# A change to a kernel

A Trainium2 kernel in raw Bass. Each change is traced through the code before it is run; then its result is given, and at the end why.

## The inputs

From the reference program:

~~~python
kernel_name = 'mk_conv_preact_d2_conv_nchw32_r4_d6d470'
~~~

The reference program's inputs, by name, type and shape:

~~~text
x: float32 [8, 32, 64, 64]
L0_conv_W_ih_f: float32 [64, 32]
L0_conv_W_hh_f: float32 [64, 16]
L0_conv_b_ih_f: float32 [64]
L0_conv_b_hh_f: float32 [64]
L0_conv_W_ih_b: float32 [64, 32]
L0_conv_W_hh_b: float32 [64, 16]
L0_conv_b_ih_b: float32 [64]
L0_conv_b_hh_b: float32 [64]
L0_conv_W_lin: float32 [32, 32]
L0_conv_b_lin: float32 [32]
L1_conv_conv_w: float32 [32, 32, 3, 3]
L1_conv_conv_b: float32 [32]
L1_conv_offx_dw_w: float32 [32, 1, 3, 3]
L1_conv_offx_dw_b: float32 [32]
L1_conv_offx_bn_g: float32 [32]
L1_conv_offx_bn_b: float32 [32]
L1_conv_offx_pw_w: float32 [9, 32, 1, 1]
L1_conv_offx_pw_b: float32 [9]
L1_conv_offy_dw_w: float32 [32, 1, 3, 3]
L1_conv_offy_dw_b: float32 [32]
L1_conv_offy_bn_g: float32 [32]
L1_conv_offy_bn_b: float32 [32]
L1_conv_offy_pw_w: float32 [9, 32, 1, 1]
L1_conv_offy_pw_b: float32 [9]
L1_conv_dscx_w: float32 [32, 32, 9]
L1_conv_dscy_w: float32 [32, 32, 9]
L1_conv_fus_w: float32 [32, 96, 1, 1]
L1_conv_fus_bn_g: float32 [32]
L1_conv_fus_bn_b: float32 [32]
~~~

## The kernel

This version passes the check below. Parts that the changes do not touch are left out, as marked.

~~~python
import concourse.bass as bass
from concourse import mybir
from contextlib import ExitStack
F32 = mybir.dt.float32
BF16 = mybir.dt.bfloat16
P = 128
Q = 4
C = 32
S = 64
PIX = S * S
L = 2 * PIX
HID = 16
K = 9
SEQ = 2 * S
DQ = Q * HID
GROUP = 4
NG = S // GROUP
ROWS = 8
CH = ROWS * S
NCH = L // CH
PAD = S + 2
PARTS = 3
ONE_ROW = 3 * C + PARTS * K
NROW = ONE_ROW + 2
HROWS = ROWS // 2
SL = HROWS * S
NSEL = Q * 4 + 2
GN_EPS = 1e-5
BN_EPS = 1e-5
GN1, GN2, BN, BNF = range(4)
(V_BLIN, V_CONVB, V_FG, V_FB, V_G1, V_G2) = range(6)
V_DWB, V_BNG, V_BNB, V_PWB = 6, 8, 10, 12
NVEC = 14
def build(nc, x, wx, whh, wlin, gate_bias, gate_ind, cw, fus, dsc, dwd, pw, dm, vec, avg, sel, pos, out):
    ACT = mybir.ActivationFunctionType
    ALU = mybir.AluOpType
    AX = mybir.AxisListType
    ds = bass.ds
    ctx = ExitStack()
    with ctx:
        def sb(name, shape, dt=F32):
            return ctx.enter_context(nc.sbuf_tensor(name, shape, dt))
        def sem(name):
            return ctx.enter_context(nc.semaphore(name))
        xs = sb("xs", [P, L])
        img = sb("img", [P, 2 * PAD * PAD])
# ... lines 47 to 50 left out
        vecs = sb("vecs", [P, NVEC])
        avgs = sb("avgs", [P, 3, P])
# ... lines 53 to 55 left out
        stats = sb("stats", [P, NCH, 6])
        small = sb("small", [P, 41])
        mv = small[:, 0:4].rearrange("p (n a) -> p n a", a=2)
        nt = small[:, 4:20].rearrange("p (a n) -> p a n", n=2)
        coef = small[:, 20:40].rearrange("p (i a n) -> p i a n", a=2, n=2)
        cbias = small[:, 40:41]
        psum = ctx.enter_context(nc.psum_tensor("psum", [P, 8 * CH], F32))
        ps = [psum[:, i * CH:(i + 1) * CH] for i in range(8)]
        xv = xs[:, :].rearrange("p (b f t) -> p b f t", b=2, f=S)
        xg = img[:, 0:L].rearrange("p (b f t) -> p b f t", b=2, f=S)
        pad = img[:, :].rearrange("p (b h w) -> p b h w", b=2, h=PAD)
        acc = seq[:, 0:L]
# ... lines 68 to 70 left out
        def region(n):
            nonlocal o
            o += n
            return wide[:, o - n:o]
# ... lines 75 to 93 left out
        h_x = wide[:, 0:L]
        h_y = wide[:, L:2 * L]
        hxv = h_x.rearrange("p (b h w) -> p b h w", b=2, h=S)
        hyt = h_y.rearrange("p (b w h) -> p b w h", b=2, w=S)
        def hy_chunk(n, rows=slice(0, P)):
            r0 = n % (NCH // 2) * ROWS
            return hyt[rows, n // (NCH // 2), :, r0:r0 + ROWS]
# ... lines 101 to 116 left out
        stats_hy = of[:, L // 2 + 2 * K * C:L // 2 + 2 * K * C + NCH * 6].rearrange("p (n s) -> p n s", s=6)
# ... lines 118 to 120 left out
        mean_in = sem("mean_in"); mean_out = sem("mean_out"); dev_in = sem("dev_in")
        var_out = sem("var_out"); sqrt_in = sem("sqrt_in"); sqrt_out = sem("sqrt_out")
        norm_done = sem("norm_done"); link = sem("link")
        xg_ready = sem("xg_ready"); x1_act = sem("x1_act"); gb_ready = sem("gb_ready"); gb_zero = sem("gb_zero"); halved = sem("halved")
        gates_ready = [sem(f"gates_ready{b}") for b in range(2)]
        sig_ready = [sem(f"sig_ready{b}") for b in range(2)]
        prod_ready = [sem(f"prod_ready{b}") for b in range(2)]
        c_ready = [sem(f"c_ready{b}") for b in range(2)]
        tc_ready = [sem(f"tc_ready{b}") for b in range(2)]
        h_ready = [sem(f"h_ready{b}") for b in range(2)]
        xst_ready = sem("xst_ready"); x_used = sem("x_used")
        hf_stored = sem("hf_stored"); h_stored = sem("h_stored"); h_last = sem("h_last")
        pool_turn = sem("pool_turn")
        lin_ready = sem("lin_ready"); x1_ready = sem("x1_ready")
        fuse_mm = sem("fuse_mm"); zeroed = sem("zeroed"); fuse_ev = sem("fuse_ev"); pool_chain = sem("pool_chain")
        pad_zero = sem("pad_zero"); pad_ready = [sem(f"pad_ready{b}") for b in range(2)]
        conv_mm = sem("conv_mm"); conv_ev = sem("conv_ev"); hx_mm = sem("hx_mm"); hx_ev = sem("hx_ev")
        hy_mm = sem("hy_mm"); hy_ev = sem("hy_ev")
        relu_x = sem("relu_x"); relu_y = sem("relu_y")
        off_mm, part1, rest1, part2, rest2, part3 = ([sem(f"{n}{a}") for a in "xy"]
                                                     for n in ("off_mm", "part1", "rest1", "part2", "rest2", "part3"))
        y8_zero = sem("y8_zero"); y8_half = sem("y8_half"); y8_read = sem("y8_read"); v8_ready = sem("v8_ready")
        xc_ready = sem("xc_ready"); oc_ready = sem("oc_ready"); d_ready = sem("d_ready"); d_read = sem("d_read"); v_ready = sem("v_ready")
        y_ready = sem("y_ready"); y_read = sem("y_read"); y8_ready = sem("y8_ready")
        out_ready = sem("out_ready"); out_read = sem("out_read"); fin_relu = sem("fin_relu"); fin_ready = sem("fin_ready")
        def pad_rows(b, row, dy, dx, n):
            return pad[:, b, ds(row + dy, n), dx:dx + S]
        def stream_gates(b, j):
            c0 = (4 * (j // GROUP) + 2 * b) * CH
            return psum[:, c0:c0 + 2 * CH].rearrange("p (g f t) -> p g f t", g=4, f=GROUP)[:, :, j % GROUP]
        UNROLL = 2 * GROUP
        HATS = 9
        def hat_tile(par, i):
            return v8[:, par, :, :] if i == 8 else vt[:, par, i // 2, 2 * (i % 2):2 * (i % 2) + 2, :]
        USES, Y8_USE = 10, 0
        def use_bank(par, u):
            return ps[(0, 2, 1)[u % 3] if par == 0 else (2, 0, 1)[u % 3]]
        def use_free(par, u):
            return (-2, 0, -1)[u] if u < 3 else u - 2
        def hat_use(i):
            return i if i < Y8_USE else i + 1
        Y_BANK, O_BANK = (3, 4, 5, 6), 7
        PAIRS = 5
        NORM_BANK = 7
        PLACES = {0: 0, 2: 1, 1: 2}
        TURN = (0, 2, 1)
        CONV_ROUNDS, made = [], [0, 0, 0]
        for m in range(3 * NCH // 4):
            kinds = (0, 2, 1, TURN[m % 3])
            CONV_ROUNDS.append([])
            for j in kinds:
                CONV_ROUNDS[m].append((j, made[j]))
                made[j] += 1
        X_PLACE = {n: i for jobs in CONV_ROUNDS for i, (j, n) in enumerate(jobs) if j == 1}
        def conv_bank(m, i):
            return ps[4 * (m % 2) + i]
        ROUNDS = 4
        RC = NCH // ROUNDS
        FUSED_AT = K * C
        BY_ACT = tuple(range(1, NCH, 3))
        def by_act(n):
            return sum(1 for m in BY_ACT if m <= n)
        def by_dve(n):
            return n + 1 - by_act(n)
        block = ctx.enter_context(nc.Block())
        def load_x(queue, n, qs):
            b, rows = n // 2, slice((n % 2) * S // 2, (n % 2 + 1) * S // 2)
            for q in qs:
                queue.dma_start(xv[C * q:C * q + C, b, rows], x[2 * q + b, :, rows, :]).then_inc(x_in[n], 16)
        def store_out(queue, c, qs, landed):
            b, h0 = c // 4, 16 * (c % 4)
            for q in qs:
                queue.dma_start(out[2 * q + b, :, h0:h0 + 16, :],
                                fin.rearrange("p (b h w) -> p b h w", b=2, h=S)[C * q:C * q + C, b, h0:h0 + 16]
                                ).then_inc(landed, 16)
        @block.sync
        def _(sp):
            for n in range(4):
                load_x(sp, n, (0, 1))
            sp.dma_start(wx_s, wx).then_inc(lstm_in, 16)
            sp.dma_start(whh_s, whh).then_inc(lstm_in, 16)
            sp.dma_start(wlin_s, wlin).then_inc(lstm_in, 16)
            sp.wait_ge(lin_ready, NCH)
            sp.dma_start(dmask, dm.bitcast(BF16)).then_inc(dmask_in, 16)
            sp.wait_ge(conv_ev, NCH)
            sp.wait_ge(norm_done, BN + 1)
            for a in range(2):
                sp.dma_start(ob[a][ONE_ROW + 1:ONE_ROW + 2, :], pos.bitcast(BF16)).then_inc(pos_in, 16)
            for c in range(8):
                sp.wait_ge(fin_ready, c + 1)
                store_out(sp, c, (0, 1), stored)
            sp.wait_ge(stored, 16 * 8 * 2)
        @block.gpsimd
        def _(pool):
            chain = [0]
            def step(ins):
                chain[0] += 1
                ins.then_inc(pool_chain, 1)
                pool.wait_ge(pool_chain, chain[0])
# ... lines 220 to 224 left out
            nc.gpsimd.nop().then_inc(h_stored, 2)
            def stage_x(rows, rows_b, par):
                nc.gpsimd.tensor_copy(xst[:, par, 0].rearrange("p f (b t) -> p f b t", b=2),
                                      xg[:, :, rows, :].rearrange("p b f t -> p f b t"))
                nc.gpsimd.tensor_copy(xst[:, par, 1, ::-1].rearrange("p f (b t) -> p f b t", b=2),
                                      xg[:, :, rows_b, :].rearrange("p b f t -> p f b t")).then_inc(xst_ready, 1)
            def store_h(rows, rows_b, par, count, stores, staged):
                for b in range(2):
                    pool.wait_ge(h_ready[b], count)
                pool.wait_ge(xst_ready, staged)
                pool.sem_inc(pool_turn, 1)
                tile = hst[:, par * GROUP:(par + 1) * GROUP]
                nc.gpsimd.tensor_copy(hall[0:DQ, rows].rearrange("p f b t -> p f (b t)"), tile[0:DQ]).then_inc(hf_stored, 1)
                pool.wait_ge(hf_stored, stores)
                pool.sem_inc(pool_turn, 1)
                nc.gpsimd.tensor_copy(hall[DQ:P, rows_b].rearrange("p f b t -> p f (b t)"), tile[DQ:P, ::-1]
                                      ).then_inc(h_stored, 1)
            def halve(w, by):
                return nc.gpsimd.tensor_scalar(w, w, by, 1.0, ALU.mult, ALU.mult)
# ... lines 244 to 263 left out
            pool.wait_ge(x_used, NG)
            nc.gpsimd.memset(pad[:, :, 0:PAD:PAD - 1, :], 0.0).then_inc(pad_zero, 1)
            nc.gpsimd.memset(pad[:, :, 1:1 + S, 0:PAD:PAD - 1], 0.0).then_inc(pad_zero, 1)
            for a in range(2):
                pool.wait_ge(off_mm[a], 2 * ROUNDS)
            def last_hat(par):
                nc.gpsimd.tensor_scalar(v8[:, par], v8[:, par], 1.0, 1.0, ALU.min, ALU.subtract).then_inc(v8_ready, 1)
            def chunk(a, b, r, g, fresh):
                for par in range(2):
# ... lines 273 to 278 left out
                    if not fresh:
                        pool.wait_ge(d_read, r * (2 * USES) + (2 * USES * g + USES * par - USES))
                    nc.gpsimd.tensor_copy(xc[:, par, :].rearrange("p (r n) -> p r n", r=HROWS), src).then_inc(xc_ready, 1)
                    if not fresh:
                        last_hat(par)
# ... lines 284 to 304 left out
        def _(act):
            for n in range(4):
                load_x(act, n, (2, 3))
            act.dma_start(vecs[:, :], vec).then_inc(misc_in, 16)
            act.dma_start(avgs[:, :, :], avg).then_inc(misc_in, 16)
            act.dma_start(gb_f, gate_bias).then_inc(lstm_in, 16)
            act.wait_ge(gb_zero, 1)
            act.dma_start(gi_b[0:12, :], gate_ind.bitcast(BF16)).then_inc(lstm_in, 16)
            def norm_sqrt(i, n):
                act.wait_ge(sqrt_in, i + 1)
                nc.scalar.activation(nt[:, 3, 0:n], nt[:, 2, 0:n], ACT.Sqrt).then_inc(sqrt_out, 1)
            norm_sqrt(GN1, 2)
            act.wait_ge(norm_done, GN1 + 1)
            nc.scalar.activation(xg[:, 1], xv[:, 1], ACT.Identity, bias=coef[:, GN1, 1, 1:2],
                                 scale=coef[:, GN1, 0, 1:2]).then_inc(xg_ready, 1)
            act.dma_start(dsc_s, dsc).then_inc(conv_in, 16)
            act.dma_start(f23_s[:, 0:3, :], fus[1]).then_inc(conv_in, 16)
            act.dma_start(cw_s, cw).then_inc(conv_in, 16)
            act.dma_start(fus_s, fus[0]).then_inc(conv_in, 16)
            act.dma_start(pws[:, :, :], pw).then_inc(conv_in, 16)
            act.dma_start(dwd_s, dwd).then_inc(conv_in, 16)
            act.dma_start(sels[:, :, :], sel.bitcast(BF16)).then_inc(conv_in, 16)
            def gate_functions(b, j, count):
                act.wait_ge(gates_ready[b], count)
                nc.scalar.activation(cells[:, b, 0:4, :], stream_gates(b, j), ACT.Tanh).then_inc(sig_ready[b], 1)
            def cell_tanh(b, count):
                act.wait_ge(c_ready[b], count)
                nc.scalar.activation(tc_[:, b], cells[:, b, 4, :], ACT.Tanh, scale=0.5).then_inc(tc_ready[b], 1)
            def act_step(j, count):
                for b in range(2):
                    gate_functions(b, j, count)
                    cell_tanh(b, count)
            for st in range(S):
                act_step(st % UNROLL, st + 1)
            for n in BY_ACT:
                act.wait_ge(lin_ready, n + 1)
                nc.scalar.activation(xv[:, :, 4 * n:4 * n + 4, :].rearrange("p b f t -> p f b t"),
                                     ps[4 + n % 3][:, :].rearrange("p (f b t) -> p f b t", f=4, b=2), ACT.Identity,
                                     bias=vecs[:, V_BLIN:V_BLIN + 1]).then_inc(x1_act, 1)
            for a in range(2):
                act.wait_ge(fuse_mm, a + 1)
                nc.scalar.activation(wc[:, a, :], ps[a][:, 0:K * C], ACT.Copy, scale=-1.0).then_inc(fuse_ev, 1)
            for n in range(3):
                m = min(4, K - 4 * n) * P
                at = FUSED_AT if n == 2 else 0
                last = nc.scalar.activation(of[:, K * P + 4 * P * n:K * P + 4 * P * n + m], ps[(2, 3, 0)[n]][:, at:at + m], ACT.Copy)
            nc.scalar.activation(cbias, ps[1][:, K * C:K * C + 1], ACT.Copy).then_inc(fuse_ev, 1)
            norm_sqrt(GN2, 2)
            act.wait_ge(norm_done, GN2 + 1)
            act.wait_ge(pad_zero, 2)
            nc.scalar.activation(pad[:, 1, 1:1 + S, 1:1 + S], xv[:, 1], ACT.Identity, bias=coef[:, GN2, 1, 1:2],
                                 scale=coef[:, GN2, 0, 1:2]).then_inc(pad_ready[1], 1)
            for m, jobs in enumerate(CONV_ROUNDS):
                for i, (j, n) in enumerate(jobs):
                    if j == 1:
                        continue
                    made_by, done = (conv_mm, conv_ev) if j == 0 else (hy_mm, hy_ev)
                    bias = cbias if j == 0 else vecs[:, V_DWB + 1:V_DWB + 2]
                    def evacuate(own, at):
                        src = conv_bank(m, i)[at, :]
                        if j == 2:
                            to, src = hy_chunk(n, own), src.rearrange("p (h w) -> p w h", h=ROWS)
                        else:
                            to = acc[own, n * CH:(n + 1) * CH]
                        return nc.scalar.activation(to, src, ACT.Identity, bias=bias[at, 0:1])
                    act.wait_ge(made_by, n + 1)
                    if i == PLACES[j]:
                        last = evacuate(slice(0, P), slice(0, P))
                    else:
                        for q in range(Q):
                            at, own = C * ((q + i) % Q), C * ((q + PLACES[j]) % Q)
                            last = evacuate(slice(own, own + C), slice(at, at + C))
                    last.then_inc(done, 1)
            norm_sqrt(BN, 2)
            def relu_y_round(rd):
                v = h_y[:, rd * RC * CH:(rd + 1) * RC * CH]
                nc.scalar.activation(v, v, ACT.Relu, bias=coef[:, BN, 1, 1:2], scale=coef[:, BN, 0, 1:2]
                                     ).then_inc(relu_y, 1)
            def parts_x(rd):
                for ready, done in ((off_mm[0], part1[0]), (rest1[0], part2[0]), (rest2[0], part3[0])):
                    for n in range(2):
                        act.wait_ge(ready, 2 * rd + n + 1)
                        nc.scalar.activation(ob[0][0:ONE_ROW + 1, (RC * rd + 2 * n) * CH:(RC * rd + 2 * n + 2) * CH],
                                             psum[0:ONE_ROW + 1, 2 * n * CH:(2 * n + 2) * CH], ACT.Identity,
                                             bias=vecs[0:ONE_ROW + 1, V_PWB:V_PWB + 1]).then_inc(done, 1)
                    if done is part1[0] and rd + 1 < ROUNDS:
                        relu_y_round(rd + 1)
            act.wait_ge(norm_done, BN + 1)
            relu_y_round(0)
            for rd in range(ROUNDS):
                parts_x(rd)
            act.wait_ge(y8_zero, 1)
            with act.Fori(0, 2 * NCH) as g:
                for par in range(2):
                    act.wait_ge(y8_ready, g * 2 + (par + 1))
                    nc.scalar.activation(y8[0:S, par, :, 0:Q:2, :], use_bank(par, Y8_USE)[0:S, 0:2 * HROWS * C].rearrange(
                        "p (r q m) -> p r q m", r=HROWS, q=2), ACT.Copy).then_inc(d_read, 1)
                    for i in range(HATS):
                        act.wait_ge(d_ready, g * (2 * HATS) + (par * HATS + i + 1))
                        nc.scalar.activation(hat_tile(par, i), use_bank(par, hat_use(i)).rearrange("p (q n) -> p q n", q=2),
                                             ACT.Abs).then_inc(d_read, 1)
            norm_sqrt(BNF, 1)
            act.wait_ge(norm_done, BNF + 1)
            for c in range(8):
                v = ds(c * (L // 8), L // 8)
                nc.scalar.activation(fin[:, v], acc[:, v], ACT.Relu, bias=coef[:, BNF, 1, 0:1],
                                     scale=coef[:, BNF, 0, 0:1]).then_inc(fin_relu, 1)
        @block.vector
        def _(dve):
            chain = [0]
            def step(ins):
                chain[0] += 1
                ins.then_inc(link, 1)
                dve.wait_ge(link, chain[0])
            def norm(i, n, eps, gamma, beta):
# ... lines 420 to 423 left out
                gm, gv = ps[NORM_BANK][:, 0:n], ps[NORM_BANK][:, 8:8 + n]
                v.tensor_copy(t[0], m).then_inc(mean_in, 1)
                dve.wait_ge(mean_out, i + 1)
                step(v.tensor_copy(t[6], gm))
                step(v.tensor_tensor(t[1], m, t[6], ALU.subtract))
                step(v.tensor_tensor(t[1], t[1], t[1], ALU.mult))
                v.tensor_tensor(t[1], t[1], var, ALU.add).then_inc(dev_in, 1)
                dve.wait_ge(var_out, i + 1)
                v.tensor_scalar(t[2], gv, float(eps), None, ALU.add).then_inc(sqrt_in, 1)
                dve.wait_ge(sqrt_out, i + 1)
                step(v.reciprocal(t[4], t[3]))
# ... lines 435 to 446 left out
                dve.wait_ge(norm_done, i + 1)
            def stats_of(src, b, lo=0, hi=NCH // 2):
                for r in range(lo, hi):
                    n = b * (NCH // 2) + r
                    last = nc.vector.bn_stats(stats[:, n, :], src(b, r))
                return last
            def aggregate(n):
                for j in range(n):
                    k = NCH // n
                    last = nc.vector.bn_aggr(mv[:, j, :], stats[:, j * k:(j + 1) * k, :])
                step(last)
# ... lines 458 to 465 left out
            nc.vector.tensor_scalar(xg[:, 0], xv[:, 0], coef[:, GN1, 0, 0:1], coef[:, GN1, 1, 0:1],
                                    ALU.mult, ALU.add).then_inc(xg_ready, 1)
            dve.wait_ge(lstm_in, 16 * 5)
            dve.wait_ge(gb_zero, 1)
# ... lines 470 to 473 left out
            nc.vector.scalar_tensor_tensor(gb_b[0:12, :], gb_2, vecs[0:12, V_G2:V_G2 + 1], gb_r,
                                           ALU.mult, ALU.add).then_inc(gb_ready, 1)
            dve.wait_ge(xg_ready, 2)
            nc.vector.tensor_copy(xst[:, 0, 0].rearrange("p f (b t) -> p f b t", b=2),
# ... lines 478 to 483 left out
            def cell(b, count):
                dve.wait_ge(sig_ready[b], count)
                nc.vector.scalar_tensor_tensor(prod[:, b].rearrange("p (g n) -> p g n", g=2), cells[:, b, 1:3, :], 1.0,
                                               cells[:, b, 0:5:4, :], ALU.add, ALU.mult).then_inc(prod_ready[b], 1)
                dve.wait_ge(prod_ready[b], count)
                nc.vector.scalar_tensor_tensor(cells[:, b, 4, :], prod[:, b, S:2 * S], 0.5, prod[:, b, 0:S],
                                               ALU.mult, ALU.add).then_inc(c_ready[b], 1)
            def hidden(b, j, count, group=None):
                if group is not None:
                    dve.wait_ge(h_stored, group)
                dve.wait_ge(tc_ready[b], count)
                nc.vector.scalar_tensor_tensor(hst[:, j, b * S:(b + 1) * S], cells[:, b, 3, :], 1.0, tc_[:, b],
                                               ALU.add, ALU.mult).then_inc(h_ready[b], 1)
            def dve_step(j, count, group):
                for b in range(2):
                    cell(b, count)
                    hidden(b, j, count, group if b == 0 and j % GROUP == 0 else None)
# ... lines 501 to 509 left out
            def stats_x1(c):
                dve.wait_ge(x1_ready, 2 * by_dve(2 * c + 1))
                dve.wait_ge(x1_act, by_act(2 * c + 1))
                for b in range(2):
                    last = nc.vector.bn_stats(stats[:, b * (NCH // 2) + c, :], flat(xs)(b, c))
                return last
            for n in range(NCH):
                if n not in BY_ACT:
                    dve.wait_ge(lin_ready, n + 1)
                    for b in range(2):
                        xr = xv[:, b, 4 * n:4 * n + 4, :]
                        nc.vector.scalar_tensor_tensor(
                            xr, ps[4 + n % 3][:, :].rearrange("p (f b t) -> p b f t", f=4, b=2)[:, b],
                            vecs[:, V_BLIN:V_BLIN + 1], xr, ALU.add, ALU.add).then_inc(x1_ready, 1)
                if n % 2 == 0 and n > 0:
                    stats_x1(n // 2 - 1)
            step(stats_x1(NCH // 2 - 1))
            aggregate(2)
            norm(GN2, 2, GN_EPS, None, None)
            dve.wait_ge(pad_zero, 2)
            nc.vector.tensor_scalar(pad[:, 0, 1:1 + S, 1:1 + S], xv[:, 0], coef[:, GN2, 0, 0:1],
                                    coef[:, GN2, 1, 0:1], ALU.mult, ALU.add).then_inc(pad_ready[0], 1)
            for m, jobs in enumerate(CONV_ROUNDS):
                for i, (j, n) in enumerate(jobs):
                    if j == 1:
                        v = h_x[:, n * CH:(n + 1) * CH]
                        dve.wait_ge(hx_mm, n + 1)
                        nc.vector.tensor_scalar(v, conv_bank(m, i)[:, :], vecs[:, V_DWB:V_DWB + 1], None, ALU.add
                                                ).then_inc(hx_ev, 1)
                for j, n in jobs:
                    if j == 2:
                        dve.wait_ge(hy_ev, n + 1)
                        last = nc.vector.bn_stats(stats_hy[:, n, :], hy_chunk(n))
                for j, n in jobs:
                    if j == 1:
                        dve.wait_ge(hx_ev, n + 1)
                        last = nc.vector.bn_stats(stats[:, n, :], h_x[:, n * CH:(n + 1) * CH])
            step(last)
            nc.vector.bn_aggr(mv[:, 0, :], stats[:, :, :])
            step(nc.vector.bn_aggr(mv[:, 1, :], stats_hy))
            norm(BN, 2, BN_EPS, vecs[:, V_BNG:V_BNG + 2], vecs[:, V_BNB:V_BNB + 2])
            def relu_round(rd):
                v = h_x[:, rd * RC * CH:(rd + 1) * RC * CH]
                step(nc.vector.tensor_scalar(v, v, coef[:, BN, 0, 0:1], coef[:, BN, 1, 0:1], ALU.mult, ALU.add))
                nc.vector.tensor_scalar(v, v, 0.0, None, ALU.max).then_inc(relu_x, 1)
            def parts_y(rd):
                for ready, done in ((off_mm[1], part1[1]), (rest1[1], part2[1]), (rest2[1], part3[1])):
                    for n in range(2):
                        dve.wait_ge(ready, 2 * rd + n + 1)
                        nc.vector.tensor_scalar(ob[1][0:ONE_ROW + 1, (RC * rd + 2 * n) * CH:(RC * rd + 2 * n + 2) * CH],
                                                psum[0:ONE_ROW + 1, (RC + 2 * n) * CH:(RC + 2 * n + 2) * CH],
                                                vecs[0:ONE_ROW + 1, V_PWB + 1:V_PWB + 2], None, ALU.add).then_inc(done, 1)
                    if done is part1[1] and rd + 1 < ROUNDS:
                        relu_round(rd + 1)
# ... lines 564 to 566 left out
            nc.vector.nop().then_inc(out_read, 2)
            def hats(r, g, par, between=None):
                for k in range(PAIRS - 1):
                    if k == 0:
# ... lines 571 to 580 left out
            def evac_y(r, g, par, q):
                dve.wait_ge(y_ready, r * (2 * Q) + (g * 2 * Q + par * Q + q + 2))
                nc.vector.tensor_copy(yt[:, par, q:q + 2], psum[:, Y_BANK[q] * CH:(Y_BANK[q] + 2) * CH].rearrange(
                    "p (q r m) -> p q r m", q=2, r=HROWS)).then_inc(y_read, 1)
            def gather(a, b, r, par, count, before=None):
                dve.wait_ge(out_ready, count)
                if before is not None:
                    dve.wait_ge(out_read, count + 1)
                r4, o = ds(r * ROWS + HROWS * par, HROWS), ps[O_BANK][:, 0:SL]
                v = accv[:, b, r4, :] if a == 0 else accv[:, b, :, r4]
                o = o.rearrange("p (r n) -> p r n" if a == 0 else "p (r n) -> p n r", r=HROWS)
                nc.vector.tensor_tensor(v, o, v, ALU.add).then_inc(out_read, 1)
                if before is not None:
                    column_stats(*before)
            def column_stats(b, r):
                return nc.vector.bn_stats(stats_y[:, ds(r + b * (NCH // 2), 1), :].rearrange("p o s -> p (o s)"),
                                          accv[:, b, :, ds(r * ROWS, ROWS)])
# ... lines 598 to 602 left out
                    def chunk(r, rprev, ahead):
                        if ahead:
                            before = (a, b, rprev, 1, r * 2 + 2 * g0)
                        elif g0:
                            last = (g0 // 8 - 1) % 2
                            before = ((g0 // 8 - 1) // 2, last, 7, 1, 2 * g0)
                        else:
                            before = None
                        hats(r, g0, 0, before)
                        hats(r, g0, 1, (a, b, r, 0, r * 2 + (2 * g0 + 1),
                                        None if a == 0 else (b, rprev) if ahead else (0, 7) if b == 1 else None))
# ... lines 614 to 616 left out
            gather(1, 1, 7, 1, 2 * 2 * NCH)
            dve.wait_ge(out_read, 2 + 2 * 2 * NCH)
            step(column_stats(1, 7))
            step(nc.vector.bn_aggr(mv[:, 0, :], stats_y))
            norm(BNF, 1, BN_EPS, vecs[:, V_FG:V_FG + 1], vecs[:, V_FB:V_FB + 1])
            for c in range(8):
                v = ds(c * (L // 8), L // 8)
                dve.wait_ge(fin_relu, c + 1)
                nc.vector.tensor_tensor(fin[:, v], fin[:, v], xs[:, v], ALU.add).then_inc(fin_ready, 1)
        @block.tensor
        def _(pe):
            mm = nc.tensor.matmul
            def norm_mm(i, n):
                m = avgs[:, 0 if i <= GN2 else 1, :]
                pe.wait_ge(mean_in, i + 1)
                mm(ps[NORM_BANK][:, 0:n], m, nt[:, 0, 0:n], start=True, stop=True).then_inc(mean_out, 1)
                pe.wait_ge(dev_in, i + 1)
                mm(ps[NORM_BANK][:, 8:8 + n], m, nt[:, 1, 0:n], start=True, stop=True).then_inc(var_out, 1)
            pe.wait_ge(misc_in, 32)
            norm_mm(GN1, 2)
            def gates_x(b, g, par, group):
                bank = ps[4 * par + 2 * b + g // 2]
                if b == 0 and g == 0:
                    pe.wait_ge(xst_ready, group)
                if g % 2 == 0:
                    for d in range(2):
                        mm(bank[DQ * d:DQ * d + DQ, :], gb_b[:, DQ * d:DQ * d + DQ],
                           gi_b[:, g * GROUP * S:(g + 2) * GROUP * S], start=True, stop=False)
                for d in range(2):
                    last = mm(bank[DQ * d:DQ * d + DQ, (g % 2) * GROUP * S:(g % 2 + 1) * GROUP * S], wx_s[:, d, g, :],
                              xst[:, par, d, :, b * S:(b + 1) * S], start=False, stop=(g % 2 == 1))
                if b == 1 and g == 3:
                    last.then_inc(x_used, 1)
            def gates_h(b, j, count):
                pe.wait_ge(h_ready[b], count)
                gates = stream_gates(b, j)
                for g in range(4):
                    for d in range(2):
                        half = slice(DQ * d, DQ * d + DQ)
                        last = mm(gates[half, g], whh_s[:, g, half],
                                  hst[:, (j - 1) % UNROLL, b * S:(b + 1) * S], start=False, stop=True,
                                  skip_group_check=True)
                last.then_inc(gates_ready[b], 1)
# ... lines 660 to 665 left out
            def pe_step(j, count, group):
                for b in range(2):
                    gates_h(b, j, count)
                    if group is not None:
                        gates_x(b, j % GROUP, 1 - j // GROUP, group)
# ... lines 671 to 675 left out
            FUSED = (2, 3, 0)
            def fuse(t):
                at = FUSED_AT if t == K - 1 else (t % 4) * P
                mm(ps[FUSED[t // 4]][:, at:at + P], cw_s[:, t, :], fus_s, start=(t % 4 == 0 and t < K - 1), stop=(t % 4 == 3))
                if t == K - 1:
                    mm(ps[1][:, K * C:K * C + 1], fus_s, vecs[:, V_CONVB:V_CONVB + 1], start=False, stop=False)
                for a in range(2):
                    last = mm(ps[a][:, t * C:(t + 1) * C], dsc_s[:, a, t, :], f23_s[:, a, :], start=(t == 0), stop=(t == K - 1))
                    if t == K - 1:
                        last.then_inc(fuse_mm, 1)
# ... lines 686 to 700 left out
            for n in range(NCH):
                if n >= 3:
                    pe.wait_ge(x1_ready, 2 * by_dve(n - 3))
                    pe.wait_ge(x1_act, by_act(n - 3))
                last = mm(ps[4 + n % 3], wlin_s, seq[:, n * 4 * SEQ:(n + 1) * 4 * SEQ], start=True, stop=n not in BY_ACT)
                if n in BY_ACT:
                    last = mm(ps[4 + n % 3], avgs[:, 2, :], xv[:, :, 4 * n:4 * n + 4, :].rearrange("p b f t -> p f b t"),
                              start=False, stop=True)
                last.then_inc(lin_ready, 1)
            norm_mm(GN2, 2)
            pe.wait_ge(fuse_ev, 3)
            for b in range(2):
                pe.wait_ge(pad_ready[b], 1)
            read = [0, 0, 0]
            for m, jobs in enumerate(CONV_ROUNDS):
                if m >= 2:
                    for j, n in CONV_ROUNDS[m - 2]:
                        read[j] = n + 1
                    pe.wait_ge(conv_ev, read[0])
                    pe.wait_ge(hx_ev, read[1])
                    pe.wait_ge(hy_ev, read[2])
                for t in range(K):
                    for i, (j, n) in enumerate(jobs):
                        b, r0 = n // (NCH // 2), n % (NCH // 2) * ROWS
                        for q in range(Q):
                            rows, to = slice(C * q, C * q + C), (q + i) % Q
                            w = cwf[rows, t, rows] if j == 0 else dwd_s[rows, j - 1, t, :]
                            last = mm(conv_bank(m, i)[C * to:C * to + C, :], w,
                                      pad[rows, b, r0 + t // 3:r0 + t // 3 + ROWS, t % 3:t % 3 + S],
                                      start=(t == 0), stop=(t == K - 1))
                        if t == K - 1:
                            last.then_inc((conv_mm, hx_mm, hy_mm)[j], 1)
            norm_mm(BN, 2)
            pe.wait_ge(conv_ev, NCH)
            pe.wait_ge(dmask_in, 16)
            for rd in range(ROUNDS):
                b, n0 = rd // 2, rd % 2 * RC
                pe.wait_ge(relu_x, rd + 1)
                pe.wait_ge(relu_y, rd + 1)
                for n in range(RC):
                    if rd > 0 and n % 2 == 0:
                        for a in range(2):
                            pe.wait_ge(part3[a], 2 * rd - 2 + n // 2 + 1)
                    r0 = slice((n0 + n) * ROWS, (n0 + n + 1) * ROWS)
                    for a in range(2):
                        for q in range(Q):
                            at = (q + (X_PLACE[b * NCH // 2 + n0 + n] if a == 0 else PLACES[2])) % Q
                            rows = slice(C * at, C * at + C)
                            rhs = (hxv if a == 0 else hyt)[rows, b, r0, :]
                            last = mm(ps[RC * a + n][C * q:C * q + C, :], pws[rows, a, :], rhs, start=True, stop=True)
                        if n % 2 == 1:
                            last.then_inc(off_mm[a], 1)
                for m, (ready, done) in enumerate(((part1, rest1), (part2, rest2))):
                    for n in range(RC):
                        for a in range(2):
                            if n % 2 == 0:
                                pe.wait_ge(ready[a], 2 * rd + n // 2 + 1)
                            last = mm(ps[RC * a + n][0:ONE_ROW + 1, :], dmask[:, m, :],
                                      ob[a][0:ONE_ROW + 1, (RC * rd + n) * CH:(RC * rd + n + 1) * CH],
                                      start=False, stop=True, skip_group_check=True)
                            if n % 2 == 1:
                                last.then_inc(done[a], 1)
            COLUMN_TILES = [slice(C * j, C * j + C) for j in range(4)]
            def free_bank(s, slots, par, u):
                if not (isinstance(s, int) and (s + slots) * USES + use_free(par, u) <= 0):
                    pe.wait_ge(d_read, s * USES + (slots * USES + use_free(par, u)))
            def dist(s, slots, par, i):
                free_bank(s, slots, par, hat_use(i))
                if hat_use(i) == Y8_USE + 3:
                    pe.wait_ge(y8_read, s + (slots + 1))
                bank = use_bank(par, hat_use(i))
                for e in range(2):
                    k = 4 * Q + e if i == 8 else 4 * (2 * (i % 2) + e) + i // 2
                    for c in COLUMN_TILES:
                        last = mm(bank[c, e * SL:(e + 1) * SL], sels[:, k, c], oc[0:NROW, par, :],
                                  start=(e == 0), stop=(e == 1))
                last.then_inc(d_ready, 1)
            def project(s, slots, par):
# ... lines 779 to 782 left out
                def ninth(tiles, r8):
                    for q, e in tiles:
                        c, at = slice(C * q, C * q + C), (2 * r8 + q // 2) * C
                        last = mm(use_bank(par, Y8_USE)[S * e:S * e + S, at:at + C], xc[c, par, r8 * S:(r8 + 1) * S],
                                  wcv[c, 0, 8, :], start=(r8 == 0 and tiles == first), stop=True, skip_group_check=True)
                    if r8 == HROWS - 1:
                        last.then_inc(y8_half if tiles == first else y8_ready, 1)
                def eight(tiles, r):
                    for q, e in tiles:
                        c = slice(C * q, C * q + C)
                        last = mm(ps[Y_BANK[q]][S * e:S * e + S, r * P:(r + 1) * P], xc[c, par, r * S:(r + 1) * S],
                                  wcv[c, 0, e:8:2, :], start=(r == 0), stop=(r == HROWS - 1))
                        done[q] += 1
                        if done[q] == 2 * HROWS:
                            last.then_inc(y_ready, 1)
# ... lines 798 to 816 left out
            GROUPS = HROWS * 5
            GROUPS_AFTER = (0, 2, 2, 3, 2, 3, 2, 3, 3, 0)
# ... lines 819 to 837 left out
            def copies(s, slots):
                pe.wait_ge(xc_ready, s + (slots + 1))
                pe.wait_ge(oc_ready, s + (slots + 1))
            def uses(s, slots, par, us, ahead):
                for u in us:
                    if u == USES - 1 and ahead:
                        copies(s, slots + 2)
                    if u != Y8_USE:
                        dist(s, slots + 1, 1 - par, u - 1)
                    g0 = sum(GROUPS_AFTER[:u])
                    for group in range(g0, g0 + GROUPS_AFTER[u]):
                        product(s, slots, par, group)
            SPLIT = 4
            def head(s, slots, par):
                project(s, slots + 1, 1 - par)
                uses(s, slots, par, range(SPLIT), True)
            def tail(s, slots, par, ahead=True):
                uses(s, slots, par, range(SPLIT, USES), ahead)
            pe.wait_ge(pos_in, 32)
# ... lines 857 to 874 left out
def layout(inputs):
# ... lines 876 to 913 left out
    vec = np.zeros((P, NVEC), f)
    for a, n in enumerate("xy"):
        w = g[f"L1_conv_dsc{n}_w"]
        pww, pwb = g[f"L1_conv_off{n}_pw_w"][:, :, 0, 0], g[f"L1_conv_off{n}_pw_b"]
        for q in range(Q):
            s = slice(q * 32, (q + 1) * 32)
            for k in range(K):
                dsc[:, a, k, s] = w[:, :, k]
            for p in range(PARTS):
                r = C * q + p * K
                pw[s, a, p * K:p * K + K] = pww.T
                vec[r:r + K, V_PWB + a] = pwb
            vec[s, V_DWB + a] = g[f"L1_conv_off{n}_dw_b"]
            vec[s, V_BNG + a] = g[f"L1_conv_off{n}_bn_g"]
            vec[s, V_BNB + a] = g[f"L1_conv_off{n}_bn_b"]
            for k in range(K):
                dwd[s, a, k][np.arange(C), np.arange(C)] = g[f"L1_conv_off{n}_dw_w"].reshape(C, 9)[:, k]
        vec[ONE_ROW, V_PWB + a] = 1
    for q in range(Q):
        s = slice(q * 32, (q + 1) * 32)
        vec[s, V_BLIN] = g["L0_conv_b_lin"]
        vec[s, V_CONVB] = g["L1_conv_conv_b"]
        vec[s, V_FG] = g["L1_conv_fus_bn_g"]
        vec[s, V_FB] = g["L1_conv_fus_bn_b"]
    vec[4:12, V_G1] = -1
    vec[8:12, V_G2] = -1
    ch = np.arange(P)
# ... lines 941 to 957 left out
    pos = np.tile(np.arange(S), L // S)[None].astype(f)
# ... lines 959 to 961 left out
def kernel(**inputs):
# ... lines 963 to 968 left out
    for name, a in layout(inputs).items():
        a = _np.ascontiguousarray(a)
        arrays[f"in_{name}_dram"] = a
        args[name] = nc.dram_tensor(f"in_{name}_dram", a.shape, _mybir.dt.from_np(a.dtype), kind="ExternalInput").ap()
    args["fus"] = (args["fus"], args.pop("f23"))
    out = nc.dram_tensor("out_0_dram", (2 * Q, C, S, S), _mybir.dt.float32, kind="ExternalOutput").ap()
# ... lines 975 to 978 left out
~~~

## The check

Each version is built for the chip and then run in the instruction-level simulator with its race detector on. The run must end, and the outputs must be finite and agree with the reference within bounds. A version can fail by a data race, a semaphore race, a deadlock, NaN or inf, wrong values, a read of memory that it has not written, or a refusal by the build. The simulator fills memory that was never written with NaN and refuses most reads of bytes that still belong to an earlier tile.

## Change 1, to the kernel above

~~~diff
--- before.py
+++ after.py
@@ -30,7 +30,8 @@
 GN1, GN2, BN, BNF = range(4)
 (V_BLIN, V_CONVB, V_FG, V_FB, V_G1, V_G2) = range(6)
 V_DWB, V_BNG, V_BNB, V_PWB = 6, 8, 10, 12
-NVEC = 14
+V_DWW = 14
+NVEC = V_DWW + 2 * K
 def build(nc, x, wx, whh, wlin, gate_bias, gate_ind, cw, fus, dsc, dwd, pw, dm, vec, avg, sel, pos, out):
     ACT = mybir.ActivationFunctionType
     ALU = mybir.AluOpType
@@ -135,7 +136,7 @@
         fuse_mm = sem("fuse_mm"); zeroed = sem("zeroed"); fuse_ev = sem("fuse_ev"); pool_chain = sem("pool_chain")
         pad_zero = sem("pad_zero"); pad_ready = [sem(f"pad_ready{b}") for b in range(2)]
         conv_mm = sem("conv_mm"); conv_ev = sem("conv_ev"); hx_mm = sem("hx_mm"); hx_ev = sem("hx_ev")
-        hy_mm = sem("hy_mm"); hy_ev = sem("hy_ev")
+        hy_mm = sem("hy_mm"); hy_ev = sem("hy_ev"); dw_first = sem("dw_first")
         relu_x = sem("relu_x"); relu_y = sem("relu_y")
         off_mm, part1, rest1, part2, rest2, part3 = ([sem(f"{n}{a}") for a in "xy"]
                                                      for n in ("off_mm", "part1", "rest1", "part2", "rest2", "part3"))
@@ -162,18 +163,33 @@
         Y_BANK, O_BANK = (3, 4, 5, 6), 7
         PAIRS = 5
         NORM_BANK = 7
-        PLACES = {0: 0, 2: 1, 1: 2}
-        TURN = (0, 2, 1)
-        CONV_ROUNDS, made = [], [0, 0, 0]
-        for m in range(3 * NCH // 4):
-            kinds = (0, 2, 1, TURN[m % 3])
-            CONV_ROUNDS.append([])
-            for j in kinds:
-                CONV_ROUNDS[m].append((j, made[j]))
-                made[j] += 1
-        X_PLACE = {n: i for jobs in CONV_ROUNDS for i, (j, n) in enumerate(jobs) if j == 1}
-        def conv_bank(m, i):
-            return ps[4 * (m % 2) + i]
+        ON_DVE = ((2, 0), (2, 4), (1, 0))
+        DW_CHUNKS = 4
+        def conv_rounds():
+            conv, hy = iter(range(NCH)), iter(range(NCH // 2, NCH))
+            hx = iter(range(DW_CHUNKS, NCH))
+            rounds = []
+            for m in range(8):
+                rounds.append([(0, 0, next(conv)), (1, 2, next(hy)),
+                               (2, 0, next(conv)) if m % 2 else (2, 1, next(hx)), (3, 1, next(hx))])
+            rounds.append([(i, 0, next(conv)) for i in (0, 2, 1, 3)])
+            return rounds
+        CONV_ROUNDS = conv_rounds()
+        CONV_ONLY = len(CONV_ROUNDS) - 1
+        JOB_NO, X_PLACE, Y_PLACE = {}, {n: 0 for n in range(DW_CHUNKS)}, (0, 1)
+        for jobs in CONV_ROUNDS:
+            for i, j, n in jobs:
+                JOB_NO[j, n] = sum(1 for key in JOB_NO if key[0] == j) + 1
+                if j == 1:
+                    X_PLACE[n] = i
+        def conv_bank(m, k):
+            return ps[4 * (m % 2) + k]
+        def dw_block(j, n):
+            r0, rows = n * ROWS, DW_CHUNKS * ROWS
+            def src(t):
+                v = pad[:, 0, r0 + t // 3:r0 + t // 3 + rows, t % 3:t % 3 + S]
+                return v if j == 1 else v.rearrange("p h w -> p w h")
+            return src, hxv[:, 0, r0:r0 + rows, :] if j == 1 else hyt[:, 0, :, r0:r0 + rows]
         ROUNDS = 4
         RC = NCH // ROUNDS
         FUSED_AT = K * C
@@ -354,28 +370,34 @@
             act.wait_ge(pad_zero, 2)
             nc.scalar.activation(pad[:, 1, 1:1 + S, 1:1 + S], xv[:, 1], ACT.Identity, bias=coef[:, GN2, 1, 1:2],
                                  scale=coef[:, GN2, 0, 1:2]).then_inc(pad_ready[1], 1)
-            for m, jobs in enumerate(CONV_ROUNDS):
-                for i, (j, n) in enumerate(jobs):
-                    if j == 1:
-                        continue
-                    made_by, done = (conv_mm, conv_ev) if j == 0 else (hy_mm, hy_ev)
-                    bias = cbias if j == 0 else vecs[:, V_DWB + 1:V_DWB + 2]
-                    def evacuate(own, at):
-                        src = conv_bank(m, i)[at, :]
-                        if j == 2:
-                            to, src = hy_chunk(n, own), src.rearrange("p (h w) -> p w h", h=ROWS)
-                        else:
-                            to = acc[own, n * CH:(n + 1) * CH]
-                        return nc.scalar.activation(to, src, ACT.Identity, bias=bias[at, 0:1])
-                    act.wait_ge(made_by, n + 1)
-                    if i == PLACES[j]:
-                        last = evacuate(slice(0, P), slice(0, P))
+            act.wait_ge(pad_ready[0], 1)
+            for j, n in ON_DVE[1:]:
+                src, to = dw_block(j, n)
+                nc.scalar.activation(to, src(0), ACT.Identity, bias=vecs[:, V_DWB + j - 1:V_DWB + j],
+                                     scale=vecs[:, V_DWW + (j - 1) * K:V_DWW + (j - 1) * K + 1]).then_inc(dw_first, 1)
+            def evacuate(m, k):
+                i, j, n = CONV_ROUNDS[m][k]
+                made_by, done = ((conv_mm, conv_ev), (hx_mm, hx_ev), (hy_mm, hy_ev))[j]
+                bias = cbias if j == 0 else vecs[:, V_DWB + j - 1:V_DWB + j]
+                act.wait_ge(made_by, JOB_NO[j, n])
+                turns = 0 if j else i
+                for own, at in {0: ((slice(0, P), slice(0, P)),),
+                                2: ((slice(0, S), slice(S, P)), (slice(S, P), slice(0, S)))}.get(
+                                    turns, [(slice(C * q, C * q + C), slice(C * ((q + turns) % Q), C * ((q + turns) % Q) + C))
+                                            for q in range(Q)]):
+                    src = conv_bank(m, k)[at, :]
+                    if j == 2:
+                        to, src = hy_chunk(n, own), src.rearrange("p (h w) -> p w h", h=ROWS)
                     else:
-                        for q in range(Q):
-                            at, own = C * ((q + i) % Q), C * ((q + PLACES[j]) % Q)
-                            last = evacuate(slice(own, own + C), slice(at, at + C))
-                    last.then_inc(done, 1)
+                        to = (acc, h_x)[j][own, n * CH:(n + 1) * CH]
+                    last = nc.scalar.activation(to, src, ACT.Identity, bias=bias[at, 0:1])
+                last.then_inc(done, 1)
+            for m in range(CONV_ONLY):
+                for k in range(4):
+                    evacuate(m, k)
             norm_sqrt(BN, 2)
+            for k in range(2):
+                evacuate(CONV_ONLY, k)
             def relu_y_round(rd):
                 v = h_y[:, rd * RC * CH:(rd + 1) * RC * CH]
                 nc.scalar.activation(v, v, ACT.Relu, bias=coef[:, BN, 1, 1:2], scale=coef[:, BN, 0, 1:2]
@@ -387,10 +409,13 @@
                         nc.scalar.activation(ob[0][0:ONE_ROW + 1, (RC * rd + 2 * n) * CH:(RC * rd + 2 * n + 2) * CH],
                                              psum[0:ONE_ROW + 1, 2 * n * CH:(2 * n + 2) * CH], ACT.Identity,
                                              bias=vecs[0:ONE_ROW + 1, V_PWB:V_PWB + 1]).then_inc(done, 1)
+                        if rd == 0 and done is part1[0] and n == 0:
+                            evacuate(CONV_ONLY, 3)
                     if done is part1[0] and rd + 1 < ROUNDS:
                         relu_y_round(rd + 1)
             act.wait_ge(norm_done, BN + 1)
             relu_y_round(0)
+            evacuate(CONV_ONLY, 2)
             for rd in range(ROUNDS):
                 parts_x(rd)
             act.wait_ge(y8_zero, 1)
@@ -529,21 +554,29 @@
             dve.wait_ge(pad_zero, 2)
             nc.vector.tensor_scalar(pad[:, 0, 1:1 + S, 1:1 + S], xv[:, 0], coef[:, GN2, 0, 0:1],
                                     coef[:, GN2, 1, 0:1], ALU.mult, ALU.add).then_inc(pad_ready[0], 1)
-            for m, jobs in enumerate(CONV_ROUNDS):
-                for i, (j, n) in enumerate(jobs):
-                    if j == 1:
-                        v = h_x[:, n * CH:(n + 1) * CH]
-                        dve.wait_ge(hx_mm, n + 1)
-                        nc.vector.tensor_scalar(v, conv_bank(m, i)[:, :], vecs[:, V_DWB:V_DWB + 1], None, ALU.add
-                                                ).then_inc(hx_ev, 1)
-                for j, n in jobs:
-                    if j == 2:
-                        dve.wait_ge(hy_ev, n + 1)
-                        last = nc.vector.bn_stats(stats_hy[:, n, :], hy_chunk(n))
-                for j, n in jobs:
-                    if j == 1:
-                        dve.wait_ge(hx_ev, n + 1)
-                        last = nc.vector.bn_stats(stats[:, n, :], h_x[:, n * CH:(n + 1) * CH])
+            def dw_stats(j, n):
+                if j == 1:
+                    return nc.vector.bn_stats(stats[:, n, :], h_x[:, n * CH:(n + 1) * CH])
+                return nc.vector.bn_stats(stats_hy[:, n, :], hy_chunk(n))
+            def round_stats(m):
+                for i, j, n in CONV_ROUNDS[m]:
+                    if j:
+                        dve.wait_ge((hx_ev, hy_ev)[j - 1], JOB_NO[j, n])
+                        last = dw_stats(j, n)
+                return last
+            for k, (j, n) in enumerate(ON_DVE):
+                src, to = dw_block(j, n)
+                weight = lambda t: vecs[:, V_DWW + (j - 1) * K + t:V_DWW + (j - 1) * K + t + 1]
+                if k == 0:
+                    step(nc.vector.tensor_scalar(to, src(0), weight(0), vecs[:, V_DWB + j - 1:V_DWB + j], ALU.mult, ALU.add))
+                else:
+                    dve.wait_ge(dw_first, k)
+                for t in range(1, K):
+                    step(nc.vector.scalar_tensor_tensor(to, src(t), weight(t), to, ALU.mult, ALU.add))
+                for c in range(DW_CHUNKS):
+                    dw_stats(j, n + c)
+                for m in ((0, 1), (2, 3, 4), (5, 6, 7))[k]:
+                    last = round_stats(m)
             step(last)
             nc.vector.bn_aggr(mv[:, 0, :], stats[:, :, :])
             step(nc.vector.bn_aggr(mv[:, 1, :], stats_hy))
@@ -626,12 +659,17 @@
         @block.tensor
         def _(pe):
             mm = nc.tensor.matmul
+            def norm_mean(i, n):
+                pe.wait_ge(mean_in, i + 1)
+                mm(ps[NORM_BANK][:, 0:n], avgs[:, 0 if i <= GN2 else 1, :], nt[:, 0, 0:n], start=True, stop=True
+                   ).then_inc(mean_out, 1)
+            def norm_var(i, n):
+                pe.wait_ge(dev_in, i + 1)
+                mm(ps[NORM_BANK][:, 8:8 + n], avgs[:, 0 if i <= GN2 else 1, :], nt[:, 1, 0:n], start=True, stop=True
+                   ).then_inc(var_out, 1)
             def norm_mm(i, n):
-                m = avgs[:, 0 if i <= GN2 else 1, :]
-                pe.wait_ge(mean_in, i + 1)
-                mm(ps[NORM_BANK][:, 0:n], m, nt[:, 0, 0:n], start=True, stop=True).then_inc(mean_out, 1)
-                pe.wait_ge(dev_in, i + 1)
-                mm(ps[NORM_BANK][:, 8:8 + n], m, nt[:, 1, 0:n], start=True, stop=True).then_inc(var_out, 1)
+                norm_mean(i, n)
+                norm_var(i, n)
             pe.wait_ge(misc_in, 32)
             norm_mm(GN1, 2)
             def gates_x(b, g, par, group):
@@ -714,24 +752,25 @@
             read = [0, 0, 0]
             for m, jobs in enumerate(CONV_ROUNDS):
                 if m >= 2:
-                    for j, n in CONV_ROUNDS[m - 2]:
-                        read[j] = n + 1
+                    for i, j, n in CONV_ROUNDS[m - 2]:
+                        read[j] = JOB_NO[j, n]
                     pe.wait_ge(conv_ev, read[0])
                     pe.wait_ge(hx_ev, read[1])
                     pe.wait_ge(hy_ev, read[2])
                 for t in range(K):
-                    for i, (j, n) in enumerate(jobs):
+                    if m == CONV_ONLY and t == K - 2:
+                        norm_mean(BN, 2)
+                    for k, (i, j, n) in enumerate(jobs):
                         b, r0 = n // (NCH // 2), n % (NCH // 2) * ROWS
                         for q in range(Q):
                             rows, to = slice(C * q, C * q + C), (q + i) % Q
                             w = cwf[rows, t, rows] if j == 0 else dwd_s[rows, j - 1, t, :]
-                            last = mm(conv_bank(m, i)[C * to:C * to + C, :], w,
+                            last = mm(conv_bank(m, k)[C * to:C * to + C, :], w,
                                       pad[rows, b, r0 + t // 3:r0 + t // 3 + ROWS, t % 3:t % 3 + S],
                                       start=(t == 0), stop=(t == K - 1))
                         if t == K - 1:
                             last.then_inc((conv_mm, hx_mm, hy_mm)[j], 1)
-            norm_mm(BN, 2)
-            pe.wait_ge(conv_ev, NCH)
+            norm_var(BN, 2)
             pe.wait_ge(dmask_in, 16)
             for rd in range(ROUNDS):
                 b, n0 = rd // 2, rd % 2 * RC
@@ -741,10 +780,12 @@
                     if rd > 0 and n % 2 == 0:
                         for a in range(2):
                             pe.wait_ge(part3[a], 2 * rd - 2 + n // 2 + 1)
+                    if rd == 0 and n != 1:
+                        pe.wait_ge(conv_ev, NCH - 2 + max(n - 1, 0))
                     r0 = slice((n0 + n) * ROWS, (n0 + n + 1) * ROWS)
                     for a in range(2):
                         for q in range(Q):
-                            at = (q + (X_PLACE[b * NCH // 2 + n0 + n] if a == 0 else PLACES[2])) % Q
+                            at = (q + (X_PLACE[b * NCH // 2 + n0 + n] if a == 0 else Y_PLACE[b])) % Q
                             rows = slice(C * at, C * at + C)
                             rhs = (hxv if a == 0 else hyt)[rows, b, r0, :]
                             last = mm(ps[RC * a + n][C * q:C * q + C, :], pws[rows, a, :], rhs, start=True, stop=True)
@@ -924,6 +965,7 @@
                 pw[s, a, p * K:p * K + K] = pww.T
                 vec[r:r + K, V_PWB + a] = pwb
             vec[s, V_DWB + a] = g[f"L1_conv_off{n}_dw_b"]
+            vec[s, V_DWW + a * K:V_DWW + (a + 1) * K] = g[f"L1_conv_off{n}_dw_w"].reshape(C, 9)
             vec[s, V_BNG + a] = g[f"L1_conv_off{n}_bn_g"]
             vec[s, V_BNB + a] = g[f"L1_conv_off{n}_bn_b"]
             for k in range(K):
~~~

### Trace

1. Hunks in order.
- Constants: `V_DWW = 14`, `NVEC = 32`. `vecs` grows by 72 bytes per partition.
- New semaphore `dw_first`.
- Schedule: nine rounds of (i, j, n); `ON_DVE`, `JOB_NO`, `X_PLACE`, `Y_PLACE`, `dw_block` (reads `pad` batch 0, writes `h_x`/`h_y`).
- ACT: waits `pad_ready[0]`, makes two first taps, then evacuates all jobs, the last four spread around the BN norm and `parts_x`.
- DVE: the tap chains, then `round_stats`; its PSUM evacuation is gone.
- PE: `norm_mm` is split, the mean matmul moves into round 8, and the `conv_ev` wait is split by bank.
- Layout: `V_DWW` columns are filled.

2. Do the jobs cover everything? Rounds 0..7 take conv 8 + 4 = 12 and round 8 takes 4, total 16. hy is 8..15, one per round. hx is 4..15: four in even rounds plus eight, 12. `ON_DVE` covers hy 0..3, hy 4..7 and hx 0..3. Each iterator ends exactly. `JOB_NO` runs to 16, 12 and 8.

3. Are the rotated places consistent? For depthwise jobs `turns = 0`, so output stays in group (q+i). `X_PLACE[n] = i` for n ≥ 4 and 0 for n < 4. hy has i = 1 for batch 1 and place 0 for batch 0, as in `Y_PLACE = (0, 1)`. The offset matmul reads at those places. Conv with i = 2 swaps halves, with i = 1 or 3 rotates by quarters, back to group q. Consistent.

4. Tap shapes: src(t) is [128, 32, 64] from `pad`; for n = 4 at t = 8 rows 34..65 and columns 2..65, within 66. For j = 2 both views are [p, 64 w, 32 h]. Weights are [P, 1] fp32, filled as `[V_DWW + a*K : V_DWW + (a+1)*K]`, so 14..31 is inside 32. Both inputs of `scalar_tensor_tensor` start at partition 0. Legal.

5. Who orders the first tap on DVE? The lines are consecutive on the Vector queue:
`nc.vector.tensor_scalar(pad[:, 0, 1:1 + S, 1:1 + S], xv[:, 0], ...).then_inc(pad_ready[0], 1)`
and then, after only function definitions, with k = 0:
`step(nc.vector.tensor_scalar(to, src(0), weight(0), ...))`.
For (2, 0), src(0) is `pad[:, 0, 0:32, 0:64]` transposed. Rows 1..31 and columns 1..63 of it are bytes the preceding instruction has just written. Is there a wait between? `dve.wait_ge(pad_zero, 2)` stands before the write and concerns Pool's borders. The `link` wait inside `step` comes after the tap is issued. `pad_ready[0]` is waited on by ACT (`act.wait_ge(pad_ready[0], 1)`) and PE, not by DVE.

6. Does queue order close it? The Trainium skill, in "VectorE: DVE Perf Modes", says that the drain after an operation does not make a same-engine read after write safe; stale tails were measured with no semaphore between two consecutive operations. The kernel's own habit agrees: it waits on `prod_ready[b]` before reading `prod`, and the removed block waited on `hx_ev` before statistics of DVE's own `h_x`. The old code had no such dependence here, since DVE did not read `pad` at all. The read is therefore unordered with the write on any schedule.

7. The remaining taps. Each goes through `step`, so the in-place chain is ordered. The other blocks wait `dw_first` ≥ 1 and ≥ 2, matching ACT's two increments in ON_DVE[1:] order. ACT's own reads wait `pad_ready[0]`. By k = 1 the step waits have also covered the pad write.

8. Early writes to `h_x`/`h_y`: earlier code wrote them only after conv matmuls. Now GN2's norm orders DVE after PE's linear matmuls and ACT's earlier work (`var_out`, `sqrt_out`), and `pad_zero` orders Pool. The region map of `wide` is left out, so no further claim is made.

9. PSUM at the end. Round 8 uses banks 0..3; `norm_mean` writes bank 7, last used by round 7's hx, whose `hx_ev` DVE awaits before `mean_in`. `norm_sqrt(BN)` before `evacuate(8, 0)` needs `var_out`, which follows matmuls needing only round 6's evacuations: no cycle. In round 0 of the offsets, n = 0 waits for 14 (banks 0, 1), n = 2 for 15, n = 3 for 16. ACT's `evacuate(8, 3)` follows `off_mm[0]` ≥ 1, which needs only n = 0 and 1. No hang.

10. `last` ordering: each `round_stats` waits on ACT's increments, and the final `step(last)` covers the in-order statistics before `bn_aggr`. Closed.

11. Weighing: schedule, counts, places and banks hold. The certain fault is step 5: DVE's first tap reads `pad` batch 0 directly behind DVE's own write with no semaphore wait. It comes before any conv round, and the race detector should report the read against that write.

Verdict before the run: it fails with a data race (chance of passing: 6 in 100).

### Result

The version failed with a data race.

~~~text
RaceCondition: Single-core race (core 0)
READ(img) without proper synchronization with prior op WRITE(img) which is DVE instruction #479, but this READ is only synchronized with DVE instructions through #478.
Prior Instruction I-1624 : DVE TensorScalarPtr wait:S[pad_zero]>=2 out=[dt.float32@img_set+67:[[8712, 128], [66, 64], [1, 64]]] in=[dt.float32@xs_set:[[8192, 128], [1, 4096]], dt.float32@small_set+24:[[41, 128], [1, 1]], dt.float32@small_set+26:[[41, 128], [1, 1]]] op0=AluOpType.mult reverse0=False op1=AluOpType.add reverse1=False apply_transpose=False is_tensor_scalar_addr=False is_scalar_tensor_tensor=False is_tensor_tensor_scan=False negate_second_output=False  update:S[pad_ready0]++1
Current Instruction I-1625 : DVE TensorScalarPtr out=[dt.float32@wide_set+8192:[[16384, 128], [64, 64], [1, 32]]] in=[dt.float32@img_set:[[8712, 128], [1, 64], [66, 32]], dt.float32@vecs_set+23:[[32, 128], [1, 1]], dt.float32@vecs_set+7:[[32, 128], [1, 1]]] op0=AluOpType.mult reverse0=False op1=AluOpType.add reverse1=False apply_transpose=False is_tensor_scalar_addr=False is_scalar_tensor_tensor=False is_tensor_tensor_scan=False negate_second_output=False  update:S[link]++1
~~~

## Trying a fix

Step 5 found this fault. I-1624 is DVE's `pad` batch 0 write, #479, which increments `pad_ready0`; I-1625 is the first tap, whose READ(img) is synchronized only through #478. A repair can supply a DVE wait on `pad_ready[0]` before the `ON_DVE` loop.

~~~diff
--- before.py
+++ after.py
@@ -565,4 +565,5 @@
                         last = dw_stats(j, n)
                 return last
+            dve.wait_ge(pad_ready[0], 1)
             for k, (j, n) in enumerate(ON_DVE):
                 src, to = dw_block(j, n)
~~~

The wait holds every tap until the batch 0 write has completed. Its semaphore has one increment, issued earlier on the same queue, so neither a deadlock nor a miscount arises. Later taps already pass through `step`, and the other blocks wait for `dw_first`. The remaining risk is a fault hidden so far, likely from early writes into `wide`, whose region map is left out, or from the split final round. Passing is the likelier outcome. Chance of passing: 83 in 100.

The patched version passed the check.

The run confirms that the missing wait was the reported fault and that no second fault shows in the checker; the patched version was not run on a chip. The patch cures the fault: the first tap now waits for the increment of the write that it reads. It takes back no part of the change. The same wait could stand in the k = 0 branch, directly before the first tap.

## Why change 1 failed

The deciding rule, in the message and on the Trainium skill's page "VectorE: DVE Perf Modes", is that queue order does not make a same-engine read after write safe. In its printed parts the original kernel never reads `pad` on DVE; PE's convolution matmuls read it, after waiting on both `pad_ready` semaphores.

Harm on a chip is unclear. For a tile read by the next instruction, the page measured stale data at the tail of the preceding write, while this tap reads no row above 31 of a write that covers rows 1..64. Row 31 may still be written late: if the write runs in 2×_2P mode, one port writes rows 1 to 32 while the other writes rows 33 to 64. Nothing in the printed code makes the tap wait until the rows that it reads have landed.

The trace in hindsight. Steps 5 and 6 decided it, and they hold.

Step 9 needs a correction where it says `var_out` "follows matmuls needing only round 6's evacuations". `norm_mean(BN, 2)` also waits for `mean_in`, which DVE reaches only after round 7's hx and hy evacuations. ACT issues those before `norm_sqrt(BN, 2)`, so there is still no cycle.

Step 8 rested partly on `norm` and the `wide` region map, both partly left out. The patched version settles for the checker the doubts on early `h_x`/`h_y` writes, bank reuse and the split `conv_ev` wait, with no second fault reported.

To carry over. When a change makes a compute engine read a buffer that the same engine has written, check that between the two the engine waits, directly or through another engine, for the completion of that write or of a later compute instruction of that engine, or makes an explicit drain. A wait that only another engine makes on the write, or a chain wait placed after the reader, does not by itself order it.
